# A change to a kernel

A Trainium2 kernel in raw Bass. Each change is traced through the code before it is run; then its result is given, and at the end why.

## The inputs

The reference program's inputs, by name, type and shape:

~~~text
L0_attn_z: float32 [4, 1024, 256]
L0_attn_ln_scale: float32 [256]
L0_attn_ln_bias: float32 [256]
L0_attn_w_qkv: float32 [256, 768]
L0_attn_w_proj: float32 [256, 256]
L0_attn_b_proj: float32 [256]
L0_ffn_index_b: int32 [512]
L0_ffn_index_t: int32 [512]
L0_ffn_sw1: float32 [128, 256]
L0_ffn_sb1: float32 [128]
L0_ffn_sw2: float32 [128, 256]
L0_ffn_sb2: float32 [128]
L0_ffn_sw3: float32 [256, 128]
L0_ffn_sb3: float32 [256]
L0_ffn_s_ln_g: float32 [128]
L0_ffn_s_ln_b: float32 [128]
L0_ffn_sg_w: float32 [1, 256]
L0_ffn_sg_b: float32 [1]
L0_ffn_eg_w: float32 [8, 256]
L0_ffn_eg_b: float32 [8]
L0_ffn_exp_bias: float32 [8]
L0_ffn_ew1: float32 [8, 128, 256]
L0_ffn_eb1: float32 [8, 128]
L0_ffn_ew2: float32 [8, 128, 256]
L0_ffn_eb2: float32 [8, 128]
L0_ffn_ew3: float32 [8, 256, 128]
L0_ffn_eb3: float32 [8, 256]
L0_ffn_sel_ln_g: float32 [128]
L0_ffn_sel_ln_b: float32 [128]
~~~

## The kernel

This version passes the check below. Parts that the changes do not touch are left out, as marked.

~~~python
import struct
from contextlib import ExitStack
import concourse.bass as bass
from concourse import mybir
P = 128
B, N, D = 4, 1024, 256
H, HD = 16, 16
E, F = 8, 128
M = 512
NT = N // P
KD = D // P
EPS = 1e-5
GH = 4
G = H // GH
HALF = 512
NH = N // HALF
HU = G * NH
QT = HALF // P
KR = 3 * HD
KM = 64 + KR
VS = HD + 1
VW = 32
MT = M // P
PRODUCTS = [(0, 0), (1, 0), (0, 1), (2, 0), (1, 1), (0, 2)]
STACK = [(par, (64 * (par ^ (r // 3)) + r % 3 * HD), k, q) for r, (k, q) in enumerate(PRODUCTS) for par in range(2)]
ONES = struct.unpack("<f", struct.pack("<HH", 0x3F80, 0x3F80))[0]
SL = HU * NT
NS = B * SL
LEAD = 12
SLOTS = NS + LEAD + 3
def ring_order():
    at = {-1: [("z", 0, i) for i in range(4)] + [("qk", 0, c, h) for c in range(2) for h in range(NH)]
          + [("v", 0, i) for i in range(4)]}
    for t in range(SLOTS):
# ... lines 35 to 57 left out
        row = fill
        if t < NS:
            row += [("max", t, j) for j in range(4)]
        if t % 8 == 1 and 0 <= t // 8 - 1 < B * HU:
# ... lines 62 to 64 left out
        at[t] = row
    last = B - 1
    at[SLOTS] = ([("a", last, i) for i in range(4)] + [("p", last, i) for i in range(4)]
                 + [("x", last, i) for i in range(4)] + [("h", last, i) for i in range(4)]
                 + [("gate",)] + [("mh", i) for i in range(2)] + [("oh",), ("te", 0), ("tg",)]
                 + [("mw", i) for i in range(2)] + [("u", last, i) for i in range(2)]
                 + [("w", last, i) for i in range(4)] + [("te", 1)])
    return at
RING_AT = ring_order()
RING = [item for t in range(-1, SLOTS + 1) for item in RING_AT[t]]
R_INDEX = {item: i for i, item in enumerate(RING)}
BY_ACT = ("z", "qk", "v", "a", "x", "u", "te", "tg")
TAKEN = {}
for _item in RING:
    _who = _item[0] in BY_ACT
    TAKEN[_item] = (_who, sum(1 for k in TAKEN if TAKEN[k][0] == _who))
X_LOADS = [("pre", 0), ("pre", 1), ("pre", 2), ("post", 0), ("pre", 3), ("post", 1), ("post", 2), ("post", 3)]
def max_item(t, j):
    p = (t % 8) * 2 + j // 2
    return p // (2 * QT) * 2 + j % 2, p // 2 % QT, p % 2
def max_column(t, j):
    h, qt, kh = max_item(t, j)
    return (h * QT + qt) * 2 + kh
def build(nc, x, ln_params, w_q, w_k, w_v, w_proj, b_proj, index_b, index_t, sw12, sb12, sw3, sb3,
          hidden_ln, gate_w, gate_b, exp_bias, ew12, ebias12, ew3, eb3, out):
    f32, bf16, i32, u32 = mybir.dt.float32, mybir.dt.bfloat16, mybir.dt.int32, mybir.dt.uint32
    ALU, ACT, AX = mybir.AluOpType, mybir.ActivationFunctionType, mybir.AxisListType
    x1_dram = nc.dram_tensor("x1_scratch", [B * N, D], f32, kind="Internal").ap()
# ... lines 93 to 95 left out
    out_rows = out.rearrange("b n d -> (b n) d")
    with ExitStack() as ctx:
        def sb(name, shape, dt=f32):
            return ctx.enter_context(nc.sbuf_tensor(name, shape, dt))
        def sem(name):
            return ctx.enter_context(nc.semaphore(name))
        x_sb = sb("x_sb", [P, NT, D])
        zn = sb("zn", [P, NT, D])
        zT = sb("zT", [P, KD, N])
        yT = sb("yT", [P, KD, N])
        x1 = sb("x1", [P, NT, D])
        hid = sb("hid", [P, NT, D])
        anat = sb("anat", [P, NT, D])
        act = sb("act", [P, NT, F])
        qkf = sb("qkf", [P, N])
        resid = sb("resid", [P, N])
        parts = sb("parts", [P, 2, 3, N], bf16)
        qp = sb("qp", [P, NH, H, HALF], bf16)
        kp = sb("kp", [P, H, N], bf16)
        vaug = sb("vaug", [P, 2, NT, VS * H + VW - VS + 1])
        prob = sb("prob", [P, 2, GH, HALF])
        oT = sb("oT", [P, 2, HALF])
        wq = sb("wq", [P, KD, D])
        wk = sb("wk", [P, KD, D])
        wv = sb("wv", [P, KD, D])
        wp = sb("wp", [P, KD, D])
        w12 = sb("w12", [P, KD, 2 * F])
        w3 = sb("w3", [P, 1, D])
        wg = sb("wg", [P, KD, 1 + E])
        bproj = sb("bproj", [P, D])
        b12 = sb("b12", [P, 2 * F])
        b3 = sb("b3", [P, D])
        bgate = sb("bgate", [P, 1 + E])
        bexp = sb("bexp", [P, E])
        eb12 = sb("eb12", [E, 2 * F])
        ebo = sb("ebo", [E, D])
        lnp = sb("lnp", [P, 2, KD])
        hln = sb("hln", [P, 4])
        mhalf = sb("mhalf", [P, NT])
        ident = sb("ident", [P, P])
        pick = sb("pick", [E, E, P])
        iota = sb("iota", [P, E])
        iotai = sb("iotai", [P, E], i32)
        mx = sb("mx", [P, 2, GH * QT * 2])
        nm = sb("nm", [P, 2, GH * QT])
        mp = sb("mp", [GH * QT, 2, 2, P], bf16)
        rsum = sb("rsum", [P, QT * GH])
        st6 = sb("st6", [P, NT, 6])
        LN = ["z", "y", "x", "u", "f", "m", "g", "e", "o"]
        mv = {k: sb("mv_" + k, [P, NT, 2]) for k in LN}
        lv = {k: sb("lv_" + k, [P, NT]) for k in LN}
        neg = {k: sb("neg_" + k, [P, B if k == "z" else 1, NT]) for k in LN}
        rstd = {k: sb("rstd_" + k, [P, B if k == "z" else 1, NT]) for k in LN}
        lv2, rstd2, rr, vn, r12 = (sb(n, [P, NT]) for n in ("lv2", "rstd2", "rr", "vn", "r12"))
        idx_in = sb("idx_in", [P, 2, MT], i32)
        idxf = sb("idxf", [P, 2, MT])
        idxn = sb("idxn", [P, 2, MT])
        idx = sb("idx", [P, MT], i32)
        gate = sb("gate", [P, MT, 1 + E])
        gexp = sb("gexp", [P, MT, 1 + E])
        gsel = sb("gsel", [P, MT, E])
        top8 = sb("top8", [P, MT, 8])
        topi = sb("topi", [P, MT, 8], u32)
        topf = sb("topf", [P, MT])
        onehot = sb("onehot", [P, MT, E])
        ohs = sb("ohs", [P, MT, E])
        sc2 = sb("sc2", [P, MT, 2])
        ex2 = sb("ex2", [P, MT, 2])
        sum2 = sb("sum2", [P, MT])
        wt2 = sb("wt2", [P, MT, 2])
        ohT = qkf[0:E, 0:M]
        ohTb = qkf[0:E, M:M + M // 2].bitcast(bf16)
        pickb = resid[0:E, HALF:N].bitcast(bf16).rearrange("p (e n) -> p e n", e=E)
        xg, xgn = anat[:, 0:MT, :], anat[:, MT:2 * MT, :]
        mhid = x_sb[:, 0:MT, :]
        mact = zn[:, :, 0:F]
        gT, eT = zT[:, 0, M:2 * M], zT[:, 1, M:2 * M]
        xm = qp[:, :, :, :].rearrange("p a h n -> p (a h n)").bitcast(f32)\
            .rearrange("p (k e m) -> p k e m", k=KD, e=E)
        zm = vaug[:, :, :, :].rearrange("p a t c -> p (a t c)")[:, 0:E * M].rearrange("p (e m) -> p e m", e=E)
        kflat = kp[:, :, :].rearrange("p h n -> p (h n)").bitcast(f32)
        we12 = kflat[:, 0:KD * E * 2 * F].rearrange("p (k e f) -> p k e f", k=KD, e=E)
        we3 = kflat[:, KD * E * 2 * F:KD * E * 2 * F + E * D].rearrange("p (e d) -> p e d", e=E)
        mout = resid[:, 0:D]
        sbuf2 = [ctx.enter_context(nc.psum_tensor(f"sc{i}", [P, 2 * HALF], f32)) for i in range(2)]
        ring = [ctx.enter_context(nc.psum_tensor(f"ring{i}", [P, HALF], f32)) for i in range(3)]
        obank = ctx.enter_context(nc.psum_tensor("obank", [P, HALF], f32))
        s_first = sem("attention_weights_loaded")
        s_const = sem("constants_loaded")
        s_made = sem("constants_made")
        s_iota = sem("iota_made")
        s_vset = sem("value_operand_preset")
        s_xin = sem("x_loaded")
        s_full = sem("score_buffer_filled")
        s_free = sem("score_buffer_taken")
        r_full = sem("ring_filled")
        rv_free = sem("ring_taken_by_vector")
        ra_free = sem("ring_taken_by_scalar")
        s_stats = {k: sem("stats_" + k) for k in LN}
        s_mean = {k: sem("mean_" + k) for k in LN}
        s_rstd = {k: sem("rstd_of_" + k) for k in LN}
        s_norm = {k: sem("normalized_" + k) for k in LN}
        s_pool = sem("pool_steps")
        s_small = sem("value_operand_zeroed")
        s_zs = sem("z_scaled")
        s_zb = sem("z_with_bias")
        s_part = sem("first_part")
        s_resid = sem("residual_of_first_part")
        s_second = sem("second_part")
        s_third = sem("third_part")
        s_pack = [sem("keys_stacked"), sem("queries_stacked")]
        s_nm = sem("negated_maxima")
        s_m1 = sem("maxima_first_part")
        s_mrow = [sem("maxima_rows_even"), sem("maxima_rows_odd")]
        s_av = sem("value_product_step")
        s_oT = sem("output_evacuated")
        s_rs = sem("reciprocal_sums")
        s_x1 = sem("x1_ready")
        s_he = sem("hidden_tanh")
        s_hc = sem("hidden_chain")
        s_res = sem("result_ready")
        s_x1st = sem("x1_stored")
        s_out = sem("out_stored")
        s_idx = sem("index_steps")
        s_idxin = sem("indices_loaded")
        s_we = sem("expert_weights_loaded")
        s_xg = sem("routed_rows_gathered")
        s_g = sem("gate_steps")
        s_ge = sem("gate_exponentials")
        s_xm = sem("masked_by_expert")
        s_mix = sem("mix_steps")
        s_scat = sem("routed_rows_stored")
        s_tfull = sem("routed_rows_transposed")
        s_tfree = sem("routed_rows_evacuated")
        s_bc = sem("routing_broadcast")
        s_pickb = sem("selector_cast")
        s_zm = sem("hidden_masked_by_expert")
        s_mef = sem("expert_hidden_filled")
        s_mof = sem("expert_out_filled")
        s_mres = sem("routed_result_ready")
        block = ctx.enter_context(nc.Block())
        def expert_bank(i):
            return sbuf2[1][:, i * HALF:(i + 1) * HALF].rearrange("p (t d) -> p t d", t=2)
        def routing(e):
            return sbuf2[0][:, e % 2 * HALF:(e % 2 + 1) * HALF]
        first_loads = [
            (lnp[:, :, :], ln_params),
            (wk[:, :, :], w_k.rearrange("(k p) n -> p k n", p=P)),
            (wq[:, :, :], w_q.rearrange("(k p) n -> p k n", p=P)),
            (wv[:, :, :], w_v.rearrange("(k p) n -> p k n", p=P)),
        ]
        const_loads = [
            (bproj[:, :], b_proj.partition_broadcast(P)),
            (wp[:, :, :], w_proj.rearrange("(k p) n -> p k n", p=P)),
            (w12[:, :, :], sw12.rearrange("(k p) n -> p k n", p=P)),
            (w3[:, 0, :], sw3),
            (wg[:, :, :], gate_w.rearrange("(k p) n -> p k n", p=P)),
            (b12[:, :], sb12.partition_broadcast(P)),
            (b3[:, :], sb3.partition_broadcast(P)),
            (bgate[:, :], gate_b.partition_broadcast(P)),
            (bexp[:, :], exp_bias.partition_broadcast(P)),
            (eb12[:, :], ebias12),
            (ebo[:, :], eb3),
            (hln[:, :], hidden_ln),
        ]
        C_FIRST = 16 * len(first_loads)
        C_ALL = 16 * len(const_loads)
        PACK = [16 * len(STACK), 16 * len(STACK) * NH]
        def x_count(kind, b):
            return 16 * (X_LOADS.index((kind, b)) + 1)
        @block.sync
        def _(sp):
            def load_x(b):
                sp.dma_start(x_sb[:, :, :], x_tiles[b, :, :, :]).then_inc(s_xin, 16)
            def pack(b, c, lo, hi):
                if lo == 0:
                    sp.wait_ge(s_third, 2 * KD * b + c + 1)
                    if b > 0:
                        sp.wait_ge(s_av, SL * (b - 1) + (SL // 2 if c < 2 else SL))
                    if b == 0 and c < 2:
                        sp.wait_ge(s_made, 2 + c)
                for par, row, k, q in STACK[lo:hi]:
                    rows, h0, src = slice(row, row + HD), c // 2 * 8 + par, slice(par * 64, par * 64 + 64)
                    if c % 2 == 0:
                        sp.dma_start(kp[rows, h0:h0 + 7:2, :], parts[src, 0, k, :]).then_inc(s_pack[0], 16)
                    else:
                        for qh in range(NH):
                            sp.dma_start(qp[rows, qh, h0:h0 + 7:2, :],
                                         parts[src, 1, q, qh * HALF:(qh + 1) * HALF]).then_inc(s_pack[1], 16)
            def pack_step(b, c, i):
                if i < 3:
                    pack(b, c, 4 * i, 4 * i + 4)
                else:
                    pack(b, c + 1, 2 * (i - 3), 2 * (i - 3) + 2)
            load_x(0)
# ... lines 291 to 300 left out
            for t in range(SLOTS):
                w, tau = divmod(t, SL)
                if t % 8 == 1 and 0 <= t // 8 - 1 < B * HU:
                    u = t // 8 - 1
                    g, qh = u % HU // NH, u % NH
                    sp.wait_ge(rv_free, TAKEN["mt", u][1] + 1)
                    for j in range(2):
                        sp.dma_start(qp[KR + j:KR + j + 1, qh, g * GH:(g + 1) * GH, :],
                                     mp[:, u % 2, j, :]).then_inc(s_mrow[u % 2], 16)
                if w < B and 12 <= tau < 21:
# ... lines 311 to 313 left out
                if 1 <= w < B and tau == 7:
                    if w + 1 < B:
                        sp.wait_ge(s_norm["z"], w + 2)
                    else:
                        sp.wait_ge(s_x1, w - 1)
                    load_x(w - 1)
# ... lines 320 to 333 left out
            sp.dma_start(out_tiles[last - 1, :, :, :], hid[:, :, :]).then_inc(s_out, 16)
            sp.wait_ge(s_av, NS)
            sp.dma_start(we12, ew12.rearrange("(k p) e f -> p k e f", p=P)).then_inc(s_we, 16)
            sp.dma_start(we3, ew3).then_inc(s_we, 16)
# ... lines 338 to 345 left out
        def _(pool):
# ... lines 347 to 354 left out
            nc.gpsimd.affine_select(out=pick[:, :, :], in_=pick[:, :, :], compare_op=ALU.not_equal, fill=1.0,
                                    base=0, pattern=[[-1, E], [0, P]], channel_multiplier=1)\
                .then_inc(s_made, 1)
            pool.wait_ge(s_made, 1)
            nc.gpsimd.memset(kp[32:64, :, :].rearrange("p h n -> p (h n)").bitcast(f32), ONES).then_inc(s_made, 1)
            nc.gpsimd.memset(qp[32:64, :, :, :].rearrange("p a h n -> p (a h n)").bitcast(f32), 0.0).then_inc(s_made, 1)
            pool.wait_ge(s_made, 3)
            pool.wait_ge(s_small, 1)
            nc.gpsimd.memset(vaug[:, :, :, 0:VS * H].rearrange("p a t (h c) -> p (a t) h c", c=VS)[:, :, :, HD:VS],
                             1.0).then_inc(s_vset, 1)
            steps = 0
            def step(ins):
                nonlocal steps
                ins.then_inc(s_pool, 1)
                steps += 1
                pool.wait_ge(s_pool, steps)
            def rstd_of(k, n, t0, T, a):
                pool.wait_ge(s_mean[k], n + 1)
                step(nc.gpsimd.tensor_scalar(lv[k][:, t0:t0 + T], mv[k][:, t0:t0 + T, 1], 1.0, EPS, ALU.mult, ALU.add))
                nc.gpsimd.tensor_tensor(rstd[k][:, a, t0:t0 + T], lv[k][:, t0:t0 + T], mhalf[:, 0:T], ALU.pow)\
                    .then_inc(s_rstd[k], 1)
            def neg_of(k, a):
                step(nc.gpsimd.tensor_scalar(neg[k][:, a, :], mv[k][:, :, 0], -1.0, 0.0, ALU.mult, ALU.add))
            def scaled(dst, src, k, a, scale, width):
                for t in range(NT):
                    ins = nc.gpsimd.tensor_scalar(dst[:, t, 0:width], src[:, t, 0:width], neg[k][:, a, t:t + 1],
                                                  scale[:, t:t + 1], ALU.add, ALU.mult)
                return ins
# ... lines 383 to 396 left out
            def z_with_bias(b):
                a = b
                pool.wait_ge(s_xin, x_count("post", b))
                if b > 0:
                    pool.wait_ge(s_res, b)
                    pool.wait_ge(s_x1st, 16 * b)
                scaled(x1, x_sb, "z", a, rstd["z"][:, a, :], D).then_inc(s_zs, 1)
                pool.wait_ge(s_zs, b + 1)
                nc.gpsimd.tensor_tensor(x1[:, :, :], x1[:, :, :],
                                        bproj[:, :].rearrange("p (o d) -> p o d", o=1).to_broadcast([P, NT, D]),
                                        ALU.add).then_inc(s_zb, 1)
            def split(b, c):
                n = 2 * KD * b + c
                pool.wait_ge(s_resid, n + 1)
                nc.gpsimd.tensor_scalar(parts[:, c % 2, 1, :], resid[:, :], 1.0, 0.0, ALU.mult, ALU.add)\
                    .then_inc(s_second, 1)
                pool.wait_ge(s_second, n + 1)
                nc.gpsimd.tensor_tensor(parts[:, c % 2, 2, :], resid[:, :], parts[:, c % 2, 1, :],
                                        ALU.subtract).then_inc(s_third, 1)
# ... lines 416 to 441 left out
                if w + 1 < B and tau in (46, 49):
                    split(w + 1, int(tau == 49))
                if 1 <= w < B and tau == 51:
                    rstd_of("u", w - 1, 0, NT, 0)
                    neg_of("u", 0)
                    pool.wait_ge(s_rstd["u"], w)
                    scaled(act, act, "u", 0, rstd["u"][:, 0, :], F).then_inc(s_norm["u"], 1)
                if 1 <= w < B and tau == 63:
                    rstd_of("f", w - 1, 0, NT, 0)
                    neg_of("f", 0)
                    pool.wait_ge(s_rstd["f"], w)
                    scaled(hid, hid, "f", 0, rstd["f"][:, 0, :], D).then_inc(s_norm["f"], 1)
                    pool.wait_ge(s_norm["f"], w)
                    nc.gpsimd.tensor_tensor(hid[:, :, :], hid[:, :, :], x1[:, :, :], ALU.add).then_inc(s_res, 1)
            z_with_bias(B - 1)
            rstd_of("y", B - 1, 0, NT, 0)
            rstd_of("x", B - 1, 0, NT, 0)
            pool.wait_ge(s_x1st, 16 * B)
            pool.wait_ge(r_full, R_INDEX["a", B - 1, 3] + 1)
            pool.wait_ge(s_idx, 7)
            for c in range(MT):
                nc.gpsimd.indirect_dma_start(xg[:, c, :], None, x1_dram,
                                             bass.IndirectOffsetOnAxis(ap=idx[:, c:c + 1].bitcast(u32), axis=0))\
                    .then_inc(s_xg, 16)
            rstd_of("m", 0, 0, MT, 0)
            rstd_of("u", B - 1, 0, NT, 0)
            rstd_of("g", 0, 0, MT, 0)
            rstd_of("e", 0, 0, 2, 0)
            rstd_of("e", 1, 2, 2, 0)
            rstd_of("f", B - 1, 0, NT, 0)
            rstd_of("o", 0, 0, MT, 0)
            pool.wait_ge(s_out, 16 * B)
            pool.wait_ge(s_mres, 1)
            for c in range(MT):
                nc.gpsimd.indirect_dma_start(out_rows,
                                             bass.IndirectOffsetOnAxis(ap=idx[:, c:c + 1].bitcast(u32), axis=0),
                                             mhid[:, c, :], None).then_inc(s_scat, 16)
            pool.wait_ge(s_scat, 16 * MT)
        @block.scalar
        def _(sc):
            def take_r(*key):
                sc.wait_ge(r_full, R_INDEX[key] + 1)
                return ring[R_INDEX[key] % 3]
            def evac_T(dst, key, i, scale=1.0, bias=0.0):
                kk, h = i // NH, i % NH
                src = take_r(*key)
                nc.scalar.activation(dst[:, kk, h * HALF:(h + 1) * HALF], src[:, :], ACT.Identity, scale=scale,
                                     bias=bias).then_inc(ra_free, 1)
            def ring_item(key):
                kind, b = key[0], key[1]
                if kind == "z":
                    i = key[2]
                    if i == 0 and b > 0:
                        sc.wait_ge(r_full, R_INDEX["qk", b - 1, 3, 1] + 1)
                    evac_T(zT, key, i, lnp[:, 0, i // NH:i // NH + 1], lnp[:, 1, i // NH:i // NH + 1])
                elif kind == "qk":
                    c, h = key[2], key[3]
                    n = 2 * KD * b + c
                    half = slice(h * HALF, (h + 1) * HALF)
                    src = take_r(*key)
                    if h == 0 and n >= 1:
                        sc.wait_ge(s_resid, n)
                    if h == 0 and n >= 2:
                        sc.wait_ge(s_third, n - 1)
                        sc.wait_ge(s_pack[c % 2], PACK[c % 2] * (n // 2))
                    nc.scalar.activation(qkf[:, half], src[:, :], ACT.Copy).then_inc(s_part, 1)
                    nc.scalar.activation(parts[:, c % 2, 0, half], src[:, :], ACT.Copy).then_inc(ra_free, 1)
                elif kind == "v":
                    i = key[2]
                    src = take_r(*key)
                    if i == 0 and b >= 2:
                        sc.wait_ge(s_av, SL * (b - 1))
                    if i == 0 and b == 0:
                        sc.wait_ge(s_vset, 1)
                    nc.scalar.activation(
                        vaug[:, b % 2, 2 * i:2 * i + 2, 0:VS * H].rearrange("p t (h c) -> p t h c", c=VS)[:, :, :, 0:HD],
                        src[:, :].rearrange("p (t h d) -> p t h d", t=2, h=H), ACT.Copy).then_inc(ra_free, 1)
                elif kind == "a":
                    evac_T(yT, key, key[2])
                elif kind == "x":
                    if key[2] == 0:
                        sc.wait_ge(r_full, R_INDEX["p", b, 3] + 1)
                    evac_T(yT, key, key[2])
                elif kind == "u":
                    evac_T(yT, key, key[2], hln[:, 0:1], hln[:, 1:2])
            def tanh(n, t0, T):
                nc.scalar.activation(act[:, t0:t0 + T, :], hid[:, t0:t0 + T, 0:F], ACT.Tanh, scale=0.5)\
                    .then_inc(s_he, 1)
            sc.wait_ge(s_first, C_FIRST)
            for key in RING_AT[-1]:
                ring_item(key)
            sc.wait_ge(s_const, C_ALL)
            for t in range(SLOTS):
                w, tau = divmod(t, SL)
                e = t - LEAD
                if 0 <= e < NS:
                    for a in range(2):
                        if e >= 2 and a == 0:
                            sc.wait_ge(s_av, e - 1)
                        sc.wait_ge(s_full, 2 * e + a + 1)
                        nc.scalar.activation(prob[:, e % 2, 2 * a:2 * a + 2, :].rearrange("p g n -> p (g n)"),
                                             sbuf2[a][:, :], ACT.Exp, scale=0.25).then_inc(s_free, 1)
                if e % 8 == 0 and 0 < e <= NS:
                    u = e // 8 - 1
                    sc.wait_ge(s_av, 8 * u + 8)
                    nc.scalar.activation(oT[:, u % 2, :], obank[:, :], ACT.Copy).then_inc(s_oT, 1)
                for key in RING_AT[t]:
                    if key[0] in BY_ACT:
                        ring_item(key)
                if 1 <= w < B and tau == 48:
                    sc.wait_ge(rv_free, TAKEN["h", w - 1, 3][1] + 1)
                    tanh(w - 1, 0, NT)
            last = B - 1
            for key in RING_AT[SLOTS]:
                if key[0] in ("a", "x"):
                    ring_item(key)
            for kk in range(KD):
                sc.wait_ge(s_tfull, kk + 1)
                nc.scalar.activation(zT[:, kk, 0:M], sbuf2[0][:, kk * M:(kk + 1) * M], ACT.Identity)\
                    .then_inc(s_tfree, 1)
            sc.wait_ge(rv_free, TAKEN["h", last, 3][1] + 1)
            tanh(last, 0, NT)
            sc.wait_ge(rv_free, TAKEN["gate",][1] + 1)
            nc.scalar.activation(gexp[:, :, :], gate[:, :, :], ACT.Tanh, scale=0.5).then_inc(s_ge, 1)
            sc.wait_ge(s_g, 8)
            nc.scalar.activation(ex2[:, :, :], sc2[:, :, :], ACT.Exp).then_inc(s_ge, 1)
            sc.wait_ge(rv_free, TAKEN["mh", 1][1] + 1)
            sc.wait_ge(r_full, R_INDEX["x", last, 3] + 1)
            nc.scalar.activation(mact[:, 0:MT, :], mhid[:, :, 0:F], ACT.Tanh, scale=0.5).then_inc(s_he, 1)
            for i in range(2):
                sc.wait_ge(s_mef, i + 1)
                nc.scalar.activation(mact[:, MT + 2 * i:MT + 2 * i + 2, :], expert_bank(i)[:, :, 0:F], ACT.Tanh, scale=0.5)\
                    .then_inc(s_he, 1)
            def evac_hidden(dst, key, width, g):
                src = take_r(*key)
                nc.scalar.activation(dst, src[:, 0:width], ACT.Identity, scale=hln[:, g:g + 1], bias=hln[:, g + 1:g + 2])\
                    .then_inc(ra_free, 1)
            evac_hidden(eT[:, 0:2 * P], ("te", 0), 2 * P, 2)
            evac_hidden(gT, ("tg",), M, 0)
            for i in range(2):
                ring_item(("u", last, i))
            evac_hidden(eT[:, 2 * P:4 * P], ("te", 1), 2 * P, 2)
        @block.tensor
        def _(pe):
            def open_r(*key):
                i = R_INDEX[key]
                if i >= 3:
                    by_act, n = TAKEN[RING[i - 3]]
                    pe.wait_ge(ra_free if by_act else rv_free, n + 1)
                return ring[i % 3]
            def open_s(i):
                if i >= 2:
                    pe.wait_ge(s_free, i - 1)
                return sbuf2[i % 2]
            def transpose_in(key, src, kk, h):
                dst = open_r(*key)
                for t in range(4):
                    ins = nc.tensor.transpose(dst[:, t * P:(t + 1) * P], src[:, 4 * h + t, kk * P:(kk + 1) * P],
                                              ident[:, :])
                ins.then_inc(r_full, 1)
            def project(key, src, i, w, kd):
                dst = open_r(*key)
                for t in range(2 * i, 2 * i + 2):
                    for k in range(kd):
                        ins = nc.tensor.matmul(dst[:, (t - 2 * i) * D:(t - 2 * i + 1) * D], src[:, k, t * P:(t + 1) * P],
                                               w[:, k, :], start=(k == 0), stop=(k == kd - 1))
                ins.then_inc(r_full, 1)
            def ring_item(key):
                kind, b = key[0], key[1]
                if kind == "z":
                    if key[2] == 0:
                        pe.wait_ge(s_norm["z"], b + 1)
                    transpose_in(key, zn, key[2] // NH, key[2] % NH)
                elif kind == "qk":
                    c, h = key[2], key[3]
                    if c == 0 and h == 0:
                        pe.wait_ge(ra_free, TAKEN["z", b, 3][1] + 1)
                    w, mt = (wk, wq)[c % 2], c // 2
                    dst = open_r(*key)
                    for k in range(KD):
                        ins = nc.tensor.matmul(dst[:, :], w[:, k, mt * P:(mt + 1) * P], zT[:, k, h * HALF:(h + 1) * HALF],
                                               start=(k == 0), stop=(k == KD - 1))
                    ins.then_inc(r_full, 1)
                elif kind == "v":
                    if key[2] == 0:
                        pe.wait_ge(ra_free, TAKEN["z", b, 3][1] + 1)
                    project(key, zT, key[2], wv, KD)
                elif kind == "a":
                    if key[2] == 0:
                        pe.wait_ge(rv_free, TAKEN["ot", HU * b + HU - 1][1] + 1)
                    transpose_in(key, anat, key[2] // NH, key[2] % NH)
                elif kind == "p":
                    if key[2] == 0:
                        pe.wait_ge(ra_free, TAKEN["a", b, 3][1] + 1)
                    project(key, yT, key[2], wp, KD)
                elif kind == "x":
                    if key[2] == 0:
                        pe.wait_ge(s_norm["x"], b + 1)
                    transpose_in(key, zn, key[2] // NH, key[2] % NH)
                elif kind == "h":
                    if key[2] == 0:
                        pe.wait_ge(ra_free, TAKEN["x", b, 3][1] + 1)
                    project(key, yT, key[2], w12, KD)
                elif kind == "u":
                    if key[2] == 0:
                        pe.wait_ge(s_norm["u"], b + 1)
                    transpose_in(key, act, 0, key[2])
                elif kind == "w":
                    if key[2] == 0:
                        pe.wait_ge(ra_free, TAKEN["u", b, 1][1] + 1)
                    project(key, yT, key[2], w3, 1)
            pe.wait_ge(s_made, 1)
            pe.wait_ge(s_first, C_FIRST)
            for key in RING_AT[-1]:
                ring_item(key)
            pe.wait_ge(s_const, C_ALL)
            for t in range(SLOTS):
                e = t - LEAD
                def max_products(js):
                    u = t // 8
                    g, qh = u % HU // NH, u % NH
                    if t % (SL // 2) == 0 and js[0] == 0:
                        k = t // (SL // 2)
                        for a in range(2):
                            pe.wait_ge(s_pack[a], PACK[a] * (k + 1))
                    for j in js:
                        h, qt, kh = max_item(t, j)
                        rows, h = slice(64 * (h % 2), 64 * (h % 2) + KR), g * GH + h
                        dst = open_r("max", t, j)
                        nc.tensor.matmul(dst[:, :], qp[rows, qh, h, qt * P:(qt + 1) * P],
                                         kp[rows, h, kh * HALF:(kh + 1) * HALF],
                                         start=True, stop=True).then_inc(r_full, 1)
                def scores(a):
                    u, kt = e // 8, e % 8
                    g, qh = u % HU // NH, u % NH
                    dst = open_s(2 * e + a)
                    if kt == 0 and a == 0:
                        pe.wait_ge(s_mrow[u % 2], 32 * (u // 2 + 1))
                    for j in range(2):
                        h = g * GH + 2 * a + j
                        ins = nc.tensor.matmul(dst[:, j * HALF:(j + 1) * HALF], kp[0:KM, h, kt * P:(kt + 1) * P],
                                               qp[0:KM, qh, h, :], start=True, stop=True)
                    ins.then_inc(s_full, 1)
                def value_product(v):
                    u, kt = v // 8, v % 8
                    b, g = u // HU, u % HU // NH
                    if kt == 0 and u > 0:
                        pe.wait_ge(s_oT, u)
                    if v % SL == 0:
                        pe.wait_ge(ra_free, TAKEN["v", b, 3][1] + 1)
                    pe.wait_ge(s_free, 2 * v + 2)
                    for i in range(GH):
                        c0 = (g * GH + i) * VS
                        ins = nc.tensor.matmul(obank[i * VW:(i + 1) * VW, :], vaug[:, b % 2, kt, c0:c0 + VW],
                                               prob[:, v % 2, i, :], start=(kt == 0), stop=(kt == NT - 1))
                    ins.then_inc(s_av, 1)
                if 0 <= e < NS:
                    scores(0)
                    scores(1)
                for key in RING_AT[t]:
                    if key[0] not in ("max", "mt", "ot"):
                        ring_item(key)
                if t < NS:
                    max_products(range(0, 2))
                if 0 <= e - 1 < NS:
                    value_product(e - 1)
                if t < NS:
                    max_products(range(2, 4))
                if t % 8 == 1 and 0 <= t // 8 - 1 < B * HU:
                    u = t // 8 - 1
                    dst = open_r("mt", u)
                    pe.wait_ge(s_nm, u + 1)
                    nc.tensor.transpose(dst[0:GH * QT, 0:P], nm[:, u % 2, :], ident[:, :]).then_inc(r_full, 1)
                if e >= 0 and e % 8 == 2 and 0 <= e // 8 - 1 < B * HU:
                    u = e // 8 - 1
                    dst = open_r("ot", u)
                    pe.wait_ge(s_oT, u + 1)
                    for c in range(QT):
                        ins = nc.tensor.transpose(dst[:, c * P:(c + 1) * P], oT[:, u % 2, c * P:(c + 1) * P], ident[:, :])
                    ins.then_inc(r_full, 1)
            last = B - 1
            for key in RING_AT[SLOTS]:
                if key[0] in ("a", "p", "x") or key[0] == "h" and key[2] < 2:
                    ring_item(key)
            pe.wait_ge(s_norm["m"], 1)
            pe.wait_ge(s_free, 2 * NS)
            for kk in range(KD):
                for t in range(MT):
                    ins = nc.tensor.transpose(sbuf2[0][:, kk * M + t * P:kk * M + (t + 1) * P],
                                              xgn[:, t, kk * P:(kk + 1) * P], ident[:, :])
                ins.then_inc(s_tfull, 1)
            for i in range(2, 4):
                ring_item(("h", last, i))
            pe.wait_ge(s_tfree, KD)
            dst = open_r("gate")
            for c in range(MT):
                for k in range(KD):
                    ins = nc.tensor.matmul(dst[:, c * 16:c * 16 + 1 + E], zT[:, k, c * P:(c + 1) * P], wg[:, k, :],
                                           start=(k == 0), stop=(k == KD - 1))
            ins.then_inc(r_full, 1)
            for i in range(MT // 2):
                project(("mh", i), zT, i, w12, KD)
            pe.wait_ge(s_g, 6)
            dst = open_r("oh")
            for c in range(MT):
                ins = nc.tensor.transpose(dst[0:E, c * P:(c + 1) * P], onehot[:, c, :], ident[:, :])
            ins.then_inc(r_full, 1)
            pe.wait_ge(rv_free, TAKEN["oh",][1] + 1)
            pe.wait_ge(s_pickb, 1)
            pe.wait_ge(s_we, 32)
            def broadcast(e, c0, width):
                nc.tensor.matmul(routing(e)[:, 0:width], pickb[:, e, :], ohTb[:, c0:c0 + width], start=True, stop=True)\
                    .then_inc(s_bc, 1)
            def open_tiles(i, bias):
                for t in range(2):
                    m = slice((2 * i + t) * P, (2 * i + t + 1) * P)
                    nc.tensor.matmul(expert_bank(i)[:, t, :], ohT[:, m], bias[:, :], start=(t == 0), stop=False,
                                     skip_group_check=True)
            def add_tiles(i, lhs, w, stop):
                for t in range(2):
                    m = slice((2 * i + t) * P, (2 * i + t + 1) * P)
                    ins = nc.tensor.matmul(expert_bank(i)[:, t, :], lhs[:, m], w, start=False, stop=stop,
                                           skip_group_check=True)
                return ins
            broadcast(0, 0, M)
            broadcast(1, 0, M)
            for i in range(2):
                open_tiles(i, eb12)
                for e in range(E):
                    for k in range(KD):
                        if i == 0:
                            pe.wait_ge(s_xm, KD * e + k + 1)
                        ins = add_tiles(i, xm[:, k, e, :], we12[:, k, e, :], e == E - 1 and k == KD - 1)
                    if i == 0 and e + 2 < E:
                        broadcast(e + 2, 0, M)
                ins.then_inc(s_mef, 1)
            def hidden_T(key, t0, T):
                dst = open_r(*key)
                for t in range(T):
                    ins = nc.tensor.transpose(dst[:, t * P:(t + 1) * P], mact[:, t0 + t, :], ident[:, :])
                ins.then_inc(r_full, 1)
            def mask_hidden(i):
                for e in range(E):
                    if E * i + e >= 2:
                        pe.wait_ge(s_zm, E * i + e - 1)
                    broadcast(e, i * 2 * P, 2 * P)
            def expert_out(i):
                open_tiles(i, ebo)
                for e in range(E):
                    pe.wait_ge(s_zm, E * i + e + 1)
                    ins = add_tiles(i, zm[:, e, :], we3[:, e, :], e == E - 1)
                ins.then_inc(s_mof, 1)
            pe.wait_ge(s_norm["e"], 1)
            hidden_T(("te", 0), MT, 2)
            pe.wait_ge(s_norm["g"], 1)
            hidden_T(("tg",), 0, MT)
            mask_hidden(0)
            pe.wait_ge(ra_free, TAKEN["tg",][1] + 1)
            for i in range(MT // 2):
                dst = open_r("mw", i)
                for t in range(2):
                    m = slice((2 * i + t) * P, (2 * i + t + 1) * P)
                    ins = nc.tensor.matmul(dst[:, t * D:(t + 1) * D], gT[:, m], w3[:, 0, :], start=True, stop=True)
                ins.then_inc(r_full, 1)
            for key in RING_AT[SLOTS]:
                if key[0] in ("u", "w"):
                    ring_item(key)
            pe.wait_ge(s_norm["e"], 2)
            hidden_T(("te", 1), MT + 2, 2)
# ... lines 811 to 814 left out
        def _(ve):
            def take_r(*key):
                ve.wait_ge(r_full, R_INDEX[key] + 1)
                return ring[R_INDEX[key] % 3]
            def stats(k, src, n, t0, T, width):
                for t in range(t0, t0 + T):
                    ins = nc.vector.bn_stats(st6[:, t, :], src[:, t, 0:width])
                ins.then_inc(s_stats[k], 1)
                ve.wait_ge(s_stats[k], n + 1)
                for t in range(t0, t0 + T):
                    ins = nc.vector.bn_aggr(mv[k][:, t, :], st6[:, t, :])
                ins.then_inc(s_mean[k], 1)
            def normalize(k, n, dst, src, t0, T, width):
                ve.wait_ge(s_rstd[k], n + 1)
                for t in range(t0, t0 + T):
                    ins = nc.vector.tensor_scalar(dst[:, t, 0:width], src[:, t, 0:width], mv[k][:, t, 0:1],
                                                  rstd[k][:, 0, t:t + 1], ALU.subtract, ALU.mult)
                ins.then_inc(s_norm[k], 1)
            def add_bias(key, t, dst, bias):
                src = take_r(*key)
                return nc.vector.tensor_tensor(dst[:, t:t + 2, :], src[:, :].rearrange("p (t d) -> p t d", t=2),
                                               bias[:, :].rearrange("p (o d) -> p o d", o=1)
                                               .to_broadcast([P, 2, D]), ALU.add).then_inc(rv_free, 1)
            def add_x1(b, i):
                src = take_r("p", b, i)
                if i == 0:
                    ve.wait_ge(s_zb, b + 1)
                nc.vector.tensor_tensor(x1[:, 2 * i:2 * i + 2, :], src[:, :].rearrange("p (t d) -> p t d", t=2),
                                        x1[:, 2 * i:2 * i + 2, :], ALU.add).then_inc(rv_free, 1)
            def gate_product(n, a, h1, h2):
                ve.wait_ge(s_he, n + 1)
                nc.vector.scalar_tensor_tensor(a, a, 1.0, h1, ALU.add, ALU.mult).then_inc(s_hc, 1)
                ve.wait_ge(s_hc, 2 * n + 1)
                nc.vector.scalar_tensor_tensor(a, a, 0.5, h2, ALU.mult, ALU.mult).then_inc(s_hc, 1)
                ve.wait_ge(s_hc, 2 * n + 2)
            def gated(n, t0, T):
                gate_product(n, act[:, t0:t0 + T, :], hid[:, t0:t0 + T, 0:F], hid[:, t0:t0 + T, F:2 * F])
            def finish(n, T):
                stats("f", hid, n, 0, T, D)
                normalize("f", n, hid, hid, 0, T, D)
                ve.wait_ge(s_norm["f"], n + 1)
                nc.vector.tensor_tensor(hid[:, 0:T, :], hid[:, 0:T, :], x1[:, 0:T, :], ALU.add)\
                    .then_inc(s_res, 1)
            def residual(b, c):
                n = 2 * KD * b + c
                ve.wait_ge(ra_free, TAKEN["qk", b, c, 1][1] + 1)
                if n >= 1:
                    ve.wait_ge(s_third, n)
                nc.vector.tensor_tensor(resid[:, :], qkf[:, :], parts[:, c % 2, 0, :], ALU.subtract)\
                    .then_inc(s_resid, 1)
            def ring_item(key):
                kind = key[0]
                if kind == "max":
                    t, j = key[1], key[2]
                    u, n = t // 8, max_column(t, j)
                    src = take_r(*key)
                    nc.vector.tensor_reduce(mx[:, u % 2, n:n + 1], src[:, :], AX.X, ALU.max).then_inc(rv_free, 1)
                    if t % 8 == 7 and j == 3:
                        ve.wait_ge(rv_free, TAKEN[key][1] + 1)
                        nc.vector.tensor_reduce(nm[:, u % 2, :], mx[:, u % 2, :].rearrange("p (n k) -> p n k", k=2),
                                                AX.X, ALU.max, negate=True).then_inc(s_nm, 1)
                elif kind == "mt":
                    u = key[1]
                    src = take_r(*key)
                    nc.vector.tensor_copy(mp[:, u % 2, 0, :], src[0:GH * QT, 0:P]).then_inc(s_m1, 1)
                    ve.wait_ge(s_m1, u + 1)
                    nc.vector.tensor_tensor(mp[:, u % 2, 1, :], src[0:GH * QT, 0:P], mp[:, u % 2, 0, :],
                                            ALU.subtract).then_inc(rv_free, 1)
                elif kind == "ot":
                    u = key[1]
                    b, g, qh = u // HU, u % HU // NH, u % NH
                    src = take_r(*key)
                    o = src[:, :].rearrange("p (c n) -> p c n", n=VW)
                    ve.wait_ge(rv_free, TAKEN[key][1])
                    if u % HU == 0 and b > 0:
                        ve.wait_ge(r_full, R_INDEX["a", b - 1, 3] + 1)
                    nc.vector.reciprocal(rsum[:, :], o[:, :, HD]).then_inc(s_rs, 1)
                    ve.wait_ge(s_rs, u + 1)
                    o4 = src[:, :].rearrange("p (q h n) -> p q h n", h=GH, n=VW)
                    r4 = rsum[:, :].rearrange("p (q h o) -> p q h o", h=GH, o=1).to_broadcast([P, QT, GH, HD])
                    a4 = anat[:, qh * QT:(qh + 1) * QT, g * GH * HD:(g + 1) * GH * HD]\
                        .rearrange("p q (h d) -> p q h d", h=GH)
                    nc.vector.tensor_tensor(a4, o4[:, :, :, 0:HD], r4, ALU.mult).then_inc(rv_free, 1)
                elif kind == "p":
                    add_x1(key[1], key[2])
                elif kind == "h":
                    add_bias(key, 2 * key[2], hid, b12)
                elif kind == "w":
                    add_bias(key, 2 * key[2], hid, b3)
            ve.wait_ge(s_xin, x_count("pre", 0))
# ... lines 905 to 924 left out
            for t in range(SLOTS):
                w, tau = divmod(t, SL)
                for key in RING_AT[t]:
                    if key[0] not in BY_ACT:
                        ring_item(key)
                if tau == 0 and w + 1 < B:
                    ve.wait_ge(s_xin, x_count("pre", w + 1))
# ... lines 932 to 1019 left out
            def expert_hidden(i):
                gate_product(B + 1 + i, mact[:, MT + 2 * i:MT + 2 * i + 2, :], expert_bank(i)[:, :, 0:F],
                             expert_bank(i)[:, :, F:2 * F])
                stats("e", mact[:, MT:2 * MT, :], i, 2 * i, 2, F)
            def expert_norm(i):
                normalize("e", i, mact[:, MT:2 * MT, :], mact[:, MT:2 * MT, :], 2 * i, 2, F)
            def masked_hidden(i):
                m = slice(i * 2 * P, (i + 1) * 2 * P)
                ve.wait_ge(ra_free, TAKEN["te", i][1] + 1)
                for e in range(E):
                    ve.wait_ge(s_bc, E + E * i + e + 1)
                    nc.vector.tensor_tensor(zm[:, e, m], eT[:, m], routing(e)[:, 0:2 * P], ALU.mult).then_inc(s_zm, 1)
            def combine(i):
                ve.wait_ge(s_mof, i + 1)
                for c in range(2 * i, 2 * i + 2):
                    ve.wait_ge(s_mix, 4 + 2 * c)
                    nc.vector.tensor_scalar(mout, expert_bank(i)[:, c - 2 * i, :], wt2[:, c, 1:2], None, ALU.mult)\
                        .then_inc(s_mix, 1)
                    ve.wait_ge(s_mix, 5 + 2 * c)
                    nc.vector.scalar_tensor_tensor(mhid[:, c, :], mhid[:, c, :], wt2[:, c, 0:1], mout,
                                                   ALU.mult, ALU.add).then_inc(s_mix, 1)
# ... lines 1041 to 1059 left out
def kernel(L0_attn_z, L0_attn_ln_scale, L0_attn_ln_bias, L0_attn_w_qkv, L0_attn_w_proj, L0_attn_b_proj,
# ... lines 1061 to 1068 left out
    def tiles_of_8_heads(w):
        return w.reshape(D, 2, 4, 2, HD).transpose(0, 1, 3, 4, 2).reshape(D, D)
# ... lines 1071 to 1089 left out
    arrays = {k: np.ascontiguousarray(v) for k, v in arrays.items()}
    nc = bacc.Bacc("TRN2", target_bir_lowering=False, num_devices=1)
    args = [nc.dram_tensor(k, a.shape, mybir.dt.from_np(a.dtype), kind="ExternalInput").ap()
            for k, a in arrays.items()]
    args.append(nc.dram_tensor("out", (B, N, D), mybir.dt.float32, kind="ExternalOutput").ap())
# ... lines 1095 to 1098 left out
~~~

## The check

Each version is built for the chip and then run in the instruction-level simulator with its race detector on. The run must end, and the outputs must be finite and agree with the reference within bounds. A version can fail by a data race, a semaphore race, a deadlock, NaN or inf, wrong values, a read of memory that it has not written, or a refusal by the build. The simulator fills memory that was never written with NaN and refuses most reads of bytes that still belong to an earlier tile. The race detector takes semaphore waits and drains, with what follows from them, as order. Queue order serves between TensorE's matmuls and transposes, except in the row-tile case below; on another engine it does not order a compute instruction's write after an earlier compute instruction's read, whatever the distance. It also counts as data races, when nothing orders them, two engines on one PSUM bank and 32-partition quadrant, reads included; two matmuls from different row tiles of one tiling mode into one bank and quadrant; and two Pool instructions in which different Q7 cores both read or both write the same 16 partitions, the cores being counted from each operand's start partition. A wait on an engine's compute instruction covers its earlier compute instructions. Most reads of SBUF or PSUM bytes last written under another tensor's name are refused, padding included.

## Change 1, to the kernel above

~~~diff
--- before.py
+++ after.py
@@ -671,17 +671,21 @@
                         nc.tensor.matmul(dst[:, :], qp[rows, qh, h, qt * P:(qt + 1) * P],
                                          kp[rows, h, kh * HALF:(kh + 1) * HALF],
                                          start=True, stop=True).then_inc(r_full, 1)
-                def scores(a):
+                def scores(a, largest):
                     u, kt = e // 8, e % 8
                     g, qh = u % HU // NH, u % NH
-                    dst = open_s(2 * e + a)
-                    if kt == 0 and a == 0:
+                    if e == 0 and a == 0:
+                        pe.wait_ge(s_made, 3)
+                    if kt == 0 and a == 0 and largest:
                         pe.wait_ge(s_mrow[u % 2], 32 * (u // 2 + 1))
-                    for j in range(2):
-                        h = g * GH + 2 * a + j
-                        ins = nc.tensor.matmul(dst[:, j * HALF:(j + 1) * HALF], kp[0:KM, h, kt * P:(kt + 1) * P],
-                                               qp[0:KM, qh, h, :], start=True, stop=True)
-                    ins.then_inc(s_full, 1)
+                    dst = open_s(2 * e + a) if largest else sbuf2[a]
+                    for low in range(2):
+                        j = low if largest else 1 - low
+                        h, rows = g * GH + 2 * a + j, slice(64 * low, 64 + KR * low)
+                        ins = nc.tensor.matmul(dst[:, j * HALF:(j + 1) * HALF], kp[rows, h, kt * P:(kt + 1) * P],
+                                               qp[rows, qh, h, :], start=largest, stop=not largest)
+                    if not largest:
+                        ins.then_inc(s_full, 1)
                 def value_product(v):
                     u, kt = v // 8, v % 8
                     b, g = u // HU, u % HU // NH
@@ -695,18 +699,25 @@
                         ins = nc.tensor.matmul(obank[i * VW:(i + 1) * VW, :], vaug[:, b % 2, kt, c0:c0 + VW],
                                                prob[:, v % 2, i, :], start=(kt == 0), stop=(kt == NT - 1))
                     ins.then_inc(s_av, 1)
-                if 0 <= e < NS:
-                    scores(0)
-                    scores(1)
                 for key in RING_AT[t]:
                     if key[0] not in ("max", "mt", "ot"):
                         ring_item(key)
-                if t < NS:
+                if 0 <= e < NS and t < NS:
+                    scores(0, True)
                     max_products(range(0, 2))
+                    scores(0, False)
+                    scores(1, True)
+                    max_products(range(2, 4))
+                    scores(1, False)
+                elif 0 <= e < NS:
+                    scores(0, True)
+                    scores(1, True)
+                    scores(0, False)
+                    scores(1, False)
+                elif t < NS:
+                    max_products(range(0, 4))
                 if 0 <= e - 1 < NS:
                     value_product(e - 1)
-                if t < NS:
-                    max_products(range(2, 4))
                 if t % 8 == 1 and 0 <= t // 8 - 1 < B * HU:
                     u = t // 8 - 1
                     dst = open_r("mt", u)
~~~

### Trace

1. Hunks in order.
 - Hunk 1: `scores(a)` becomes `scores(a, largest)`. A wait `s_made >= 3` is added at e=0, a=0. The `s_mrow` wait is kept for `largest`. `open_s` is called only for `largest`. The single contraction over `0:KM` is split into `rows = slice(64 * low, 64 + KR * low)`, accumulated over two calls in `sbuf2[a]`. `s_full` rises only on the second call.
 - Hunk 2: `RING_AT[t]` items move ahead of the scores, the scores interleave with `max_products`, and `value_product` moves behind all four max products. It touches the ring banks, `sbuf2`, `obank`, `rv_free` and `s_free`.

2. Operand extents. low=0 gives rows 0:64 (K=64), and low=1 gives rows 64:112 (K=48). Together they cover the old 0:112. The start partitions 0 and 64 are legal row positions. Each output is [128, 512] f32, exactly one 2 KiB bank. `sbuf2[a]` has 1024 columns, so j=0 and j=1 are separate banks. All are bf16 operands as before, so legality holds.

3. Does each head receive both halves once?
 - largest: low=0 gives j=0 with rows 0:64; low=1 gives j=1 with rows 64:112.
 - not largest: low=0 gives j=1 with rows 0:64; low=1 gives j=0 with rows 64:112.
 - j=0 therefore gets both halves, and so does j=1.
 The first write to each bank has `start=True`, and the second has `start=False`. The Trainium skill says `first_mm` clears the bits over that bank and the written quadrants only. Max products between the two calls go to ring banks, so no bit of these banks is cleared in between. The sums are complete if the two writes land in order.

4. Who wrote rows 0:64? Rows 32:64 of `kp` and `qp` are set by the two Pool memsets, whose increments raise `s_made` to 2 and 3. The added wait for 3 covers both. Rows 0:48 and 64:112 come from the packs, awaited through `s_pack` in `max_products` at t=0, long before e=0 (t=12). Rows 48 and 49 of `qp` come from the `mp` DMAs. The wait on `s_mrow[u % 2] >= 32 * (u // 2 + 1)` runs before the first largest matmul and so precedes the later not-largest ones. This closes.

5. Row tiles, first trip t=12, e=0, u=0, g=0, qh=0. The PE order is:
 - M1: rows 0:64 into `sbuf2[0]` bank j=0, start.
 - M2: rows 64:112 into `sbuf2[0]` bank j=1, start.
 - max(12,0): `max_item` gives h=0, so rows 0:48 into a ring bank.
 - max(12,1): h=1, so rows 64:112 into the next ring bank.
 - M3: rows 0:64 into bank j=1, stop.
 - M4: rows 64:112 into bank j=0, stop, with `s_full` += 1.
 Both K=64 and K=48 occupy a 64-row tile with all 128 columns, so this is one tiling mode with row tiles at 0 and 64. M2 and M3 write one bank, j=1, in all four quadrants from different row tiles. M1 and M4 do the same in bank j=0. In the old code a single K=112 matmul spanned both tiles, so no such pair existed in `sbuf2`.

6. Does a semaphore order M1 before M4, or M2 before M3? The only waits between them are those of `open_r("max", 12, 0)` and `open_r("max", 12, 1)`. With i the index of max(12,0), they await the taking of RING[i-3] and RING[i-2]. Both items precede max(12,0) in the ring. The ring items of t=12 are now issued before the scores, and those of t=11 earlier still. Their matmuls therefore stand before M1 in the PE queue, and a wait through them covers nothing from M1 on. `scores(0, False)` has no wait of its own: `open_s` is skipped and `s_mrow` is skipped. At e=0, `s_made` is also reached again with a=0, but it tells of Pool work only. Nothing closes this pair.

7. Is queue order enough? The Trainium skill (PSUM) says different row tiles cannot access one PSUM bank at the same time and that software must synchronise them; two such TensorE writes raise a collision or silently wrong sums. The tensor engine page does report matmuls starting and ending in program order, but row tiles overlap, so an ordered end does not separate the accesses. The check takes queue order except across row tiles of one tiling mode that write one bank and quadrant. The two max matmuls in between are distance and no wait.

8. The second half of the same step: `scores(1, True)` then max(12,2), max(12,3), then `scores(1, False)`. max(12,3) awaits the taking of max(12,0), issued after `scores(0, True)` but before `scores(1, True)`. It does not cover the latter's two matmuls. max(12,2) awaits the item before max(12,0). So `sbuf2[1]` shows the same unordered pair.

9. Middle and last trips. At t=60, e=48: `open_s(96)` awaits `s_free >= 95` and `open_s(97)` awaits `s_free >= 96`; those concern Exp of e=47, not the current writes. In the tail, with SL=64 and NS=256, t=256..267 take the `elif 0 <= e < NS` branch: `scores(0, True)`, `scores(1, True)`, `scores(0, False)`, `scores(1, False)`. The only wait after `scores(0, True)` is `open_s(2 * e + 1)`, for the previous step's Exp. The pair is unordered there too, on every trip.

10. Could the moved ring items deadlock? Scalar at slot t runs Exp of e before its ring items, and Exp needs the scores that the PE now issues after `RING_AT[t]`. A PE item waiting on a Scalar item of the same slot would hang. That needs a fourth fill item, or a stage wait such as "p" on "a" within one slot. The fill rule is in the left-out part of `ring_order`, so this stays undecided. Waits on earlier slots' items are served, because the earlier scores are already issued.

11. `value_product(e - 1)` moved behind max(t,2) and max(t,3). Those wait only on Vector taking ring items, and Vector's max reductions need no value product. `s_free >= 2 * v + 2` still guards `prob`, and `s_oT` guards `obank`. This closes. `s_full` is raised once per buffer, on M4, so the Scalar wait `2 * e + a + 1` keeps its count, and M4's wait covers the earlier matmuls of the queue.

12. Weighing. The certain fault is the pair of accumulating writes from row tiles 0 and 64 into one `sbuf2` bank with no semaphore between, first met at t=12 and independent of schedule. The possible hang of step 10 rests on unseen lines and ranks below. The expected report is a data race on PSUM between the largest and the remaining score products.

Verdict before the run: it fails with a data race (chance of passing: 5 in 100).

### Result

The version failed with a data race.

~~~text
PsumBankConflict: PSUM bank conflict (core 0): PE WRITE(sc0) and the earlier PE WRITE(sc0) both use PSUM bank 1, partitions 0-31, and nothing orders them: the earlier instruction is PE instruction #115 and engine PE is only synchronized with PE instructions through #112. PSUM collision: two Tensor Engine matmuls from different row tiles (stationary operands at SBUF partitions 64 and 0, tiling mode 64x128) write the same PSUM bank quadrant (partitions 0-127 and 0-127) without ordering. The PE array runs different row tiles of one tiling mode concurrently; on trn2 this is NRT error 1004 (PSUM_COLLISION) at 4 or more fp32 columns per matmul and silently wrong sums at 1-2 columns.
Prior Instruction I-2882 :  PE Matmult out=[dt.float32@sc0_set+512:[[1024, 128], [1, 512]]] in=[dt.bfloat16@qp_set+1049088:[[16384, 48], [1, 512]], dt.bfloat16@kp_set+1049600:[[16384, 48], [1, 128]]] start_tensor_calc=True stop_tensor_calc=False tile_size=(64, 128) tile_position=(64, 0) 
Current Instruction I-2888 :  PE Matmult wait:S[constants_made]>=3 out=[dt.float32@sc0_set+512:[[1024, 128], [1, 512]]] in=[dt.bfloat16@qp_set+512:[[16384, 64], [1, 512]], dt.bfloat16@kp_set+1024:[[16384, 64], [1, 128]]] start_tensor_calc=False stop_tensor_calc=True tile_size=(64, 128) tile_position=(0, 0) 
~~~

## Trying a fix

Steps 5 and 6 found this race: #115 is M2 into bank 1, I-2888 is M3 from row tile 0, and the order ends at #112. A semaphore from both opening halves must precede either closing half. The lines also hide a deadlock: `max(t, 2)` awaits the slot's last fill item, which Scalar takes only after both Exps, while `scores(1, False)` follows it.

~~~diff
--- before.py
+++ after.py
@@ -189,4 +189,5 @@
         s_full = sem("score_buffer_filled")
         s_free = sem("score_buffer_taken")
+        s_half = sem("score_half_filled")
         r_full = sem("ring_filled")
         rv_free = sem("ring_taken_by_vector")
@@ -680,4 +681,6 @@
                         pe.wait_ge(s_mrow[u % 2], 32 * (u // 2 + 1))
                     dst = open_s(2 * e + a) if largest else sbuf2[a]
+                    if not largest:
+                        pe.wait_ge(s_half, 2 * e + 2)
                     for low in range(2):
                         j = low if largest else 1 - low
@@ -685,6 +688,5 @@
                         ins = nc.tensor.matmul(dst[:, j * HALF:(j + 1) * HALF], kp[rows, h, kt * P:(kt + 1) * P],
                                                qp[rows, qh, h, :], start=largest, stop=not largest)
-                    if not largest:
-                        ins.then_inc(s_full, 1)
+                    ins.then_inc(s_half if largest else s_full, 1)
                 def value_product(v):
                     u, kt = v // 8, v % 8
@@ -703,20 +705,13 @@
                     if key[0] not in ("max", "mt", "ot"):
                         ring_item(key)
-                if 0 <= e < NS and t < NS:
-                    scores(0, True)
-                    max_products(range(0, 2))
-                    scores(0, False)
-                    scores(1, True)
-                    max_products(range(2, 4))
-                    scores(1, False)
-                elif 0 <= e < NS:
+                if 0 <= e < NS:
                     scores(0, True)
                     scores(1, True)
                     scores(0, False)
                     scores(1, False)
-                elif t < NS:
-                    max_products(range(0, 4))
                 if 0 <= e - 1 < NS:
                     value_product(e - 1)
+                if t < NS:
+                    max_products(range(0, 4))
                 if t % 8 == 1 and 0 <= t // 8 - 1 < B * HU:
                     u = t // 8 - 1
~~~

Each step raises `s_half` twice, so `2 * e + 2` covers all four opening matmuls and leaves no uncounted increment; `open_s` orders the next step. Scores and the value product now precede every max product, so Scalar can finish its Exps and the `obank` copy before a fill item must be free. The risk left is `RING_AT[t]` ahead of the scores: a stage wait within one slot would hang, though one fill item per slot seems likely. Chance of passing: 84 in 100.

The patched version passed the check.

The run confirms the patched version, untried on a chip. The `s_half` waits cure the race in both buffers and the tail. "Must precede either" is too strong: a closing call needs only its own buffer's opening call, `2 * e + a + 1`. The deadlock was never run; like "one fill item per slot", it rests on left-out placement. The patch gives up the max products placed between score halves; those hunks were not tested alone.

## Why change 1 failed

The deciding rule is in the check and in the Trainium skill's PSUM page: queue order does not serve between different row tiles of one tiling mode that write one bank and quadrant. Before the change, the single matmul over `0:KM` spanned both tiles and made no such pair in `sbuf2`. A chip could be harmed if two such writes run at the same time: that page reports a collision error at four or more fp32 columns, and each write here has 512.

The trace in hindsight. The forecast was right; steps 5 to 7 decided it.

Step 5, "`max_item` gives h=0" and "h=1": at t=12, p = 8, so h is 2 and 3; the row ranges stand.

Step 10, "That needs a fourth fill item, or a stage wait": one Scalar-taken item among a row's last three fill items suffices. `max(t,0)` to `max(t,2)` await those items before `scores(1, False)`, while Scalar first waits for that call's `s_full`.

Step 11, "Those wait only on Vector": `open_r` waits on `ra_free if by_act else rv_free`, so a max product can wait on Scalar. Where e is a multiple of 8, Scalar's copy of `obank` waits for the value product that the change moved behind them.

This hang is likely, since `at[-1]` holds z, qk and v for batch 0 only, but the placement is left out and it was not run. The patched version issues all scores and the value product before any max product, which removes both cycles.

To carry over. When two matmuls from different row tiles of one tiling mode write one PSUM bank and quadrant, as the parts of this split contraction do, check that a completion wait or an explicit drain orders the first before the second; the max products in between gave no such order here. When the issue order also moves, recheck which engine frees each ring item against what that engine waits for first.
